# A change to a kernel

A Trainium2 kernel in raw Bass. Each change is traced through the code before it is run; then its result is given, and at the end why.

## The inputs

From the reference program:

~~~python
kernel_name = 'mk_gnn_resnorm_d4_gnn_r8_8fa63c'
~~~

The reference program's inputs, by name, type and shape:

~~~text
x: float32 [6250, 128]
src: int32 [106250]
dst: int32 [106250]
edge_attr_128: float32 [106250, 128]
edge_attr_16: float32 [106250, 16]
edge_attr_64: float32 [106250, 64]
L0_gnn_eps: float32 [4]
L0_gnn_W1: float32 [4, 128, 128]
L0_gnn_b1: float32 [4, 128]
L0_gnn_bn1_g: float32 [4, 128]
L0_gnn_bn1_b: float32 [4, 128]
L0_gnn_W2: float32 [4, 128, 128]
L0_gnn_b2: float32 [4, 128]
L0_gnn_bn2_g: float32 [4, 128]
L0_gnn_bn2_b: float32 [4, 128]
L0_gnn_obn_g: float32 [4, 128]
L0_gnn_obn_b: float32 [4, 128]
L0_gnn_ln_g: float32 [128]
L0_gnn_ln_b: float32 [128]
L0_gnn_fp_W1: float32 [128, 256]
L0_gnn_fp_b1: float32 [256]
L0_gnn_fp_ln1_g: float32 [256]
L0_gnn_fp_ln1_b: float32 [256]
L0_gnn_fp_W2: float32 [256, 128]
L0_gnn_fp_b2: float32 [128]
L0_gnn_fp_ln2_g: float32 [128]
L0_gnn_fp_ln2_b: float32 [128]
L1_gnn_W_S_w: float32 [128, 128]
L1_gnn_W_S_b: float32 [128]
L1_gnn_W_T_w: float32 [128, 128]
L1_gnn_W_T_b: float32 [128]
L1_gnn_T_w: float32 [128, 64]
L1_gnn_T_b: float32 [128]
L2_gnn_We: float32 [16, 128]
L2_gnn_be: float32 [128]
L2_gnn_W1: float32 [4, 128, 128]
L2_gnn_b1: float32 [4, 128]
L2_gnn_W2: float32 [4, 128, 128]
L2_gnn_b2: float32 [4, 128]
L2_gnn_gamma: float32 [4, 128]
L2_gnn_beta: float32 [4, 128]
L3_gnn_WQ: float32 [128, 128]
L3_gnn_WK: float32 [128, 128]
L3_gnn_WV: float32 [128, 128]
L3_gnn_WE: float32 [128, 128]
L3_gnn_bn_gamma: float32 [128]
L3_gnn_bn_beta: float32 [128]
~~~

## The kernel

This version passes the check below. Parts that the changes do not touch are left out, as marked.

~~~python
from contextlib import ExitStack
import numpy as np
import concourse.bass as bass
from concourse import mybir
F32, I32, U8, U16 = mybir.dt.float32, mybir.dt.int32, mybir.dt.uint8, mybir.dt.uint16
BF16 = mybir.dt.bfloat16
ALU, ACT = mybir.AluOpType, mybir.ActivationFunctionType
PE_E, DVE_E, SP_E = mybir.EngineType.PE, mybir.EngineType.DVE, mybir.EngineType.SP
ds = bass.ds
N, E, D = 6250, 106250, 128
P = 128
LAYERS = 4
# ... lines 13 to 19 stand in the diff
PER = 4
RING = 4
COLS = -(-E // (P * PER * RING)) * PER * RING
E_PAD = COLS * P
LOADS = COLS // PER // RING
NT = 125
NTILES = N // NT
BKT = NTILES + 1
NODES_PAD = BKT * P
UNIT = 4
GSLOTS = P * UNIT
GROUPS = ((E + (UNIT - 1) * NTILES * NTILES) // UNIT + NTILES * (P - 1)) // P + 1
Q = 8
COPIES = 16
TRIPS = -(-GROUPS // (2 * Q)) * 2
GROUPS = TRIPS * Q
UNITS = GROUPS * P
SLOTS = UNITS * UNIT
SURE = E // GSLOTS
GCOLS = -(-GROUPS // P)
HB = 8
PIECES = 8
PGROUPS = GROUPS // PIECES
ATRIPS = GROUPS // RING
assert E_PAD - E <= GSLOTS and GROUPS % PIECES == 0 and GROUPS % RING == 0 and TILES * P // NT == NTILES
MAGIC = 12582912.0
FIFTHS = 5
FIFTH_W = NTILES // FIFTHS * D
EARLY = NTILES * (D - NT)
assert N <= NODES_PAD - EARLY
BLK = 2 * NT
NBLK = N // BLK
SLOTS_PS = 5
SWEEPS = NBLK // SLOTS_PS
AX = A64 + 2
REC = 328
AT_EH, AT_EA, AT_A64, AT_META = 0, D, 2 * D, 2 * D + AX
MSG_W = UNIT * D
XT, HT, AC, NA, RE = range(5)
SUMS_W = D + HEADS
def weight_columns():
    at, where = 0, {}
    for name, width in (("w1", LAYERS * D), ("w2", LAYERS * D), ("v1", LAYERS * D), ("v2", LAYERS * D),
                        ("f1", 2 * D), ("f2", 2 * D), ("ws", D), ("wt", D), ("we", D), ("kv", 2 * D), ("q", D)):
        where[name] = at
# ... lines 65 to 145 left out
    def link(self, ins):
        self.mark(ins)
        self.wait()
# ... lines 149 to 153 left out
def program(nc, A):
    ctx = ExitStack()
    with ctx:
# ... lines 157 to 164 left out
        node_row = {w: nc.dram_tensor(f"node_row_{w}", [UNITS], I32) for w in "ds"}
# ... lines 166 to 168 left out
        dst_tile_row = nc.dram_tensor("dst_tile_row", [E_PAD], U8).ap()
        ea_units = nc.dram_tensor("ea_units", [UNITS, MSG_W], F32).ap()
        table = {"out": A["out"], "kv": nc.dram_tensor("kv_table", [N, 2 * D], F32).ap()}
        rec_units = rec.rearrange("(u j) w -> u (j w)", j=UNIT)
        rec_gpj = rec[0:SLOTS, :].rearrange("(g p j) w -> p g j w", p=P, j=UNIT)
        node_bytes = {w: node_row[w].bitcast(U8).ap() for w in "ds"}
# ... lines 175 to 179 left out
        node = {w: sb(f"node_{w}", [P, GROUPS * UNIT], U8) for w in "ds"}
        unit_at = {w: sb(f"unit_at_{w}", [P, GROUPS], I32) for w in "ds"}
# ... lines 182 to 184 left out
        gath = sb("gath", [P, Q, MSG_W])
        onehot = sb("onehot", [P, RING, GSLOTS])
        row_b = sb("row_b", [P, 2 * Q // RING, RING * GSLOTS], U8)
# ... lines 188 to 190 left out
        part = sb("part", [P, 1])
# ... lines 192 to 198 left out
        shift = sb("shift", [P, NTILES])
        eps1 = sb("eps1", [P, LAYERS])
        ps = ctx.enter_context(nc.psum_tensor("ps", [P, 8, 512], F32))
        def T(b, n=N, rows_=P):
            return big[0:rows_, b * NODES_PAD:b * NODES_PAD + n]
        def nat(b, w=D):
            return big[0:NT, b * NODES_PAD:b * NODES_PAD + NTILES * w].rearrange("p (t w) -> p t w", w=w)
        def weight(name, off=0, width=D):
            return weights[:, W_AT[name] + off:W_AT[name] + off + width]
        def row(name, width=D):
            name, l = name if isinstance(name, tuple) else (name, 0)
            at = R_AT[name] + l * D
            return rows[0:NT, at:at + width]
        def feat(name):
            return feats[:, C_AT[name]:C_AT[name] + 1]
        at = [0]
        def part_of_big(shape, start=None):
            if start is not None:
                at[0] = start
            n = int(np.prod(shape[1:]))
            v = big[0:shape[0], at[0]:at[0] + n]
            at[0] += n
            assert at[0] <= 5 * NODES_PAD
            if len(shape) == 5:
                v = v.rearrange("p (a b c d) -> p a b c d", a=shape[1], b=shape[2], c=shape[3])
            elif len(shape) == 4:
                v = v.rearrange("p (a b c) -> p a b c", a=shape[1], b=shape[2])
            elif len(shape) == 3:
                v = v.rearrange("p (a b) -> p a b", a=shape[1])
            return v
        meta_e = part_of_big([P, COLS, 3], HT * NODES_PAD).bitcast(I32)
        tiles_of_e = part_of_big([P, 2, COLS])
        tile_f = {w: tiles_of_e[:, k, :] for k, w in enumerate("ds")}
        oh_e = part_of_big([P, RING * PER * BKT]).bitcast(BF16)\
            .rearrange("p (r t k b) -> p r t k b", r=RING, t=2, k=PER)
        prod = part_of_big([P, PER, 2, BKT])
        look = part_of_big([P, PER, 2])
        rank_e = part_of_big([P, PER])
        unit_i = part_of_big([P, PER]).bitcast(I32)
        same = part_of_big([P, PER, PER * P])
        earlier = part_of_big([P, PER * P])
        lower = earlier[:, (PER - 1) * P:]
        earlier_ps = ps[:, 1, :]
        before = part_of_big([P, P])
# ... lines 243 to 249 stand in the diff
        blank = part_of_big([P, UNIT, REC], RE * NODES_PAD)
        attr_t = part_of_big([P, RING, PER * P])
        a16_t = gath[0:A16_4, 0:RING, 0:P]
        key_i = {w: part_of_big([P, COLS]).bitcast(I32) for w in "ds"}
        key_f = part_of_big([P, COLS])
        assert at[0] <= 5 * NODES_PAD
        rec_r = part_of_big([P, RING, PER, REC], XT * NODES_PAD)
        bucket = part_of_big([P, COLS])
        assert at[0] <= HT * NODES_PAD
        small = gath[:, 4:8, :].rearrange("p a b -> p (a b)")
        sm_at = [0]
        def of_small(shape):
            n = int(np.prod(shape[1:]))
            v = small[0:shape[0], sm_at[0]:sm_at[0] + n]
            sm_at[0] += n
            assert sm_at[0] <= 4 * MSG_W
            return v if len(shape) == 2 else v.rearrange("p (a b) -> p a b", a=shape[1])
        hist_u, hist_in, pre = (of_small([BKT, 2, BKT]) for _ in range(3))
        base_u = of_small([BKT, 2, BKT])
        quad, some, blank_f = (of_small([BKT, BKT]) for _ in range(3))
        groups_of = of_small([BKT, 2])
        start_of = of_small([BKT, 2])
        groups_b = of_small([BKT, 2, P])
        starts_row = of_small([P, 2, BKT])
        le = of_small([P, BKT])
        col_part = of_small([P, GCOLS])
        tiles_f = of_small([P, 2, GCOLS])
        last_f = of_small([1, BKT])
        trash_at = of_small([P, 1])
        blank_at = sb("blank_at", [BKT, BKT], I32)
        tiles_i = sb("tiles_i", [P, 5, GCOLS], I32)
        oh_h = onehot[:, :, :].rearrange("p a b -> p (a b)")[:, 0:2 * 2 * HB * BKT]\
            .rearrange("p (r t k b) -> p r t k b", r=2, t=2, k=HB)
        keys_t = gath[:, 0, 0:P].bitcast(U16).rearrange("p (b e) -> p b e", b=2)
        dst_tiles_t = gath[:, 0, P:P + P // 2].bitcast(U8).rearrange("p (b e) -> p b e", b=2)
        src_v = gath[:, 1:3, :].rearrange("p a b -> p (a b)")[:, 0:COLS].bitcast(I32)
        meta_in = part_of_big([P, GROUPS, UNIT, 4], HT * NODES_PAD).bitcast(I32)
        pair = part_of_big([P, GROUPS, 2], AC * NODES_PAD).bitcast(I32)
        group_at = part_of_big([P, GROUPS]).bitcast(I32)
        pair_to = part_of_big([P, GROUPS]).bitcast(I32)
        pair_blank = row_b[:, 0:2, :].rearrange("p a b -> p (a b)")[:, 0:GROUPS * 8].bitcast(I32)\
            .rearrange("p (g w) -> p g w", w=2)
        att_re = part_of_big([P, Q // 2, UNIT * REC], RE * NODES_PAD)
        att_gath = gath[:, :, :].rearrange("p r f -> p (r f)")[:, 0:(Q // 2 - 1) * UNIT * REC]\
# ... lines 294 to 299 left out
        ea_r = part_of_big([P, Q, MSG_W], HT * NODES_PAD)
# ... lines 301 to 304 left out
        kv_r = part_of_big([P, RING, PER, 2 * D], NA * NODES_PAD)
        eh_r = part_of_big([P, RING, PER, D])
# ... lines 307 to 317 left out
        keys_in, vals_in, loaded = sem("keys_in"), sem("vals_in"), sem("loaded")
        consts, pool_step = sem("consts"), sem("pool_step")
        dve_chain, score_chain = sem("dve_chain"), sem("score_chain")
        blank_made, zeroed, tail_blank = sem("blank_made"), sem("zeroed"), sem("tail_blank")
        keys_made, keys_turned, keys_kept, keys_out = sem("keys_made"), sem("keys_turned"), sem("keys_kept"), sems("keys_out", 2)
# ... lines 323 to 329 left out
        att_in, att2_in, key_in, rec_out = sems("att_in"), sems("att2_in"), sems("key_in"), sems("rec_out")
        tile_in = sems("tile_in")
# ... lines 332 to 399 left out
            return ps[:, SLOTS_PS + j % HIDDEN_PS, 0:BLK]
        def tiles_of(engine, which, g, count_):
            return nc.values_load_multi_w_load_instructions(
                tile_at[0:1, which, ds(g, count_)], engines=[engine], min_val=0,
                max_val=NTILES * SUMS_W if which == ATT_D else NODES_PAD - P,
                skip_runtime_bounds_check_because="they are tile numbers times a width")[1]
        SUM_D, SUM_S, NAT_D, NAT_S, ATT_D = range(5)
        own = {"sum": ("s", NAT_S, "d", SUM_D), "msg": ("s", NAT_S, "d", SUM_D), "attr": ("d", NAT_D, "s", NAT_S)}
        PASSES = ("sum",) * LAYERS + ("attr",) + ("msg",) * LAYERS
        unit_ring = gath[:, :, :].rearrange("p r (k f) -> p r k f", f=D)
        def units_of(way, g):
            if way == "attr":
                return rec[ds(g * GSLOTS, GSLOTS), AT_EA:AT_EA + D].rearrange("(p j) w -> p j w", j=UNIT)
            return msg_units[ds(g * P, P), :].rearrange("p (j w) -> p j w", j=UNIT)
        @block.sync
        def _(sp):
            def setup(n):
                for w, name in (("d", "dst"), ("s", "src")):
                    sp.dma_start(key_i[w], A[f"{name}_key"]).then_inc(keys_in, 16)
                sp.dma_start(src_v, A["src_val"]).then_inc(vals_in, 16)
                for dst, src in ((weights[:, :], A["weights"]), (feats[:, :], A["feats"]),
                                 (rows[:, :], A["rows"].partition_broadcast(P)),
                                 (attr_w[:, :], A["attr_w"]),
                                 (nat(NA), A["x"].rearrange("(t p) w -> p t w", p=NT))):
                    sp.dma_start(dst, src).then_inc(loaded, 16)
                sp.wait_ge(blank_made, 1)
                sp.dma_start(rec_units[SURE * P:UNITS + P, :].rearrange("(g p) w -> p g w", p=P),
                             blank.rearrange("p j w -> p (j w)").unsqueeze(1)
                             .to_broadcast([P, GROUPS + 1 - SURE, UNIT * REC])).then_inc(tail_blank, 16)
                sp.dma_start(pair_s[0:UNITS, :].rearrange("(p g) w -> p (g w)", p=P), pair_blank.rearrange("p g w -> p (g w)"))\
                  .then_inc(zeroed, 16)
                sp.dma_start(msg_units[UNITS:UNITS + P, :].rearrange("p (j w) -> p j w", j=UNIT), blank[:, :, 0:D])\
                  .then_inc(zeroed, 16)
            def prepare():
                sp.wait_ge(rows_made, 1)
                with nc.allow_non_contiguous_dma(reason="a few hundred values"):
                    sp.dma_start(tile_row.rearrange("a k p -> p a k"), tiles_i[:, :, :]).then_inc(rows_moved, 16)
                sp.wait_ge(tail_blank, 16)
                with sp.Fori(0, BKT) as i:
                    c = sp.value_load(last_at[0:1, ds(i, 1)], min_val=0, max_val=UNITS - P)
                    sp.dma_start(rec_units[ds(c, P), :], blank.rearrange("p j w -> p (j w)")).then_inc(last_blank, 16)
                sp.wait_ge(rows_moved, 16)
                sp.dma_start(tile_at[:, :, :], tile_row.rearrange("a k p -> a (k p)")[:, 0:GROUPS].unsqueeze(0))\
                  .then_inc(rows_moved, 16)
# ... lines 444 to 450 stand in the diff
                    for q in range(RING):
                        if not first:
                            sp.wait_ge(ranked, RING * i + q - RING + 1)
# ... lines 454 to 469 stand in the diff
            def metadata(n):
                for k in range(PIECES):
                    g = slice(k * PGROUPS, (k + 1) * PGROUPS)
                    for j in range(UNIT):
                        sp.dma_start(meta_in[:, g, j, :], rec_gpj[:, g, j, AT_META:AT_META + 4].bitcast(I32))\
                          .then_inc(meta_loaded[k], 16)
                sp.dma_start(T(XT), A["x_t"]).then_inc(src_in, 16)
                with nc.allow_non_contiguous_dma(reason="one word of each unit"):
                    sp.wait_ge(pair_made, PIECES)
                    sp.dma_start(node_row["d"].ap().rearrange("(g p) -> p g", p=P),
                                 node["d"][:, :].bitcast(I32)).then_inc(rows_out, 16)
                sp.wait_ge(pair_out, 16 * GROUPS)
                sp.dma_start(pair, pair_s[0:UNITS, :].rearrange("(a b) w -> a b w", a=P)).then_inc(pair_in, 16)
                sp.wait_ge(words_made, 1)
                sp.dma_start(node_row["s"].ap().rearrange("(a b) -> a b", a=P), group_at).then_inc(rows_out, 16)
                sp.wait_ge(rows_out, 32)
                sp.wait_ge(src_in, 16)
                sp.nop(nofuse=True).then_inc(stage_done, 1)
            def edges(n, way, l):
                w = own[way][0]
                base, laps_before = n["edges"] * GROUPS, n["edges"] * TRIPS
                if way == "attr":
                    sp.wait_ge(ea_kept, 16 * COPIES)
                def lap(i, first, last):
                    for h in range(2):
                        for q in range(Q):
                            g = i * (2 * Q) + h * Q + q
                            sp.wait_ge(evicted, base + g + 1)
                            sp.dma_start(units_of(way, g), unit_ring[:, q, :, :]).then_inc(stored[q], 16)
                laps(sp, TRIPS // 2, lap)
                if n["edges"] == 0:
                    units_by = pair_s[0:UNITS, :].rearrange("(g p) w -> p g w", p=P)
                    with nc.allow_non_contiguous_dma(reason="one word of each unit"):
                        sp.dma_start(node["s"][:, :].bitcast(I32), units_by[:, :, 0]).then_inc(src_in, 16)
                        sp.dma_start(unit_at["s"][:, :], units_by[:, :, 1]).then_inc(src_in, 16)
                if way == "sum":
                    for k in range(l * COPIES // LAYERS, (l + 1) * COPIES // LAYERS):
                        u = slice(k * UNITS // COPIES, (k + 1) * UNITS // COPIES)
                        sp.dma_start(ea_units[u, :].rearrange("u (j w) -> u j w", j=UNIT),
                                     rec[u.start * UNIT:u.stop * UNIT, AT_EA:AT_EA + D]
                                     .rearrange("(u j) w -> u j w", j=UNIT)).then_inc(ea_kept, 16)
                if way == "msg":
                    before_it = n["edges", way]
                    def load_ea(i, first):
# ... lines 514 to 518 left out
            def attn(n):
                def load_row(i, q):
                    sp.dma_start(row_b[:, q // RING, q % RING * GSLOTS:(q % RING + 1) * GSLOTS],
                                 node_bytes["d"][ds((i * Q + q) * GSLOTS, GSLOTS)].partition_broadcast(P))\
# ... lines 523 to 540 left out
        def _(pool):
            def setup(n):
                pool.iota(iota[:, :], [[1, P]], base=0, channel_multiplier=0,
                          allow_small_or_imprecise_dtypes=True).then_inc(consts, 1)
                pool.iota(part[:, :], [[0, 1]], base=0, channel_multiplier=1,
# ... lines 546 to 614 left out
        def _(pe):
# ... lines 616 to 623 left out
                    pe.transpose(ps[0:w, 1 + b % 2, P:2 * P], tile_f["d"][:, b * P:b * P + w], ident[:, :])\
                      .then_inc(keys_turned, 1)
                def trip(i, first):
                    for r in range(2):
                        pe.wait_ge(hist_hot, 2 * i + r + 1)
                        for k in range(HB):
                            last = pe.matmul(ps[0:BKT, 0, 0:BKT], oh_h[:, r, 0, k, :], oh_h[:, r, 1, k, :],
                                             start=first and r == 0 and k == 0, stop=True, skip_group_check=True)
                        last.then_inc(hist_read, 1)
                rolled(pe, COLS // HB // 2, trip)
                pe.wait_ge(table_step, 1)
                pe.transpose(ps[0:BKT, 3, 0:BKT], hist_u[:, 0, :], ident[0:BKT, 0:BKT]).then_inc(table_sums, 1)
                pe.wait_ge(table_step, 2)
                for w in range(2):
                    pe.matmul(ps[:, 4, w * 64:w * 64 + BKT], groups_b[:, w, :], before[0:BKT, 0:BKT], start=True, stop=True)
                pe.matmul(ps[:, 4, 128:128 + BKT], groups_b[:, 0, :], ident[0:BKT, 0:BKT], start=True, stop=True)
                pe.matmul(ps[0:BKT, 5, 0:2], before[0:BKT, 0:BKT], groups_of[:, :], start=True, stop=True)\
                  .then_inc(table_sums, 1)
                pe.wait_ge(table_step, 3)
                pe.transpose(ps[0:BKT, 6, 0:BKT], base_u[:, 1, :], ident[0:BKT, 0:BKT]).then_inc(table_sums, 1)
                pe.wait_ge(keys_kept, -(-COLS // P))
                pe.matmul(run, ident[0:BKT, 0:BKT], quad[:, :], start=True, stop=True).then_inc(run_ready, 1)
            def scatter(n):
                def lap(i, first, last_lap):
                    for q in range(RING):
                        g, r = RING * i + q, q % 2
                        pe.wait_ge(pair_hot, g + 1)
                        pe.wait_ge(tab_kept, g + 1)
                        for k in range(PER):
                            last = pe.matmul(run, oh_e[:, q, 0, k, :], oh_e[:, q, 1, k, :], start=False, stop=True,
                                             skip_group_check=True)
                        last.then_inc(run_ready, 1)
                        pe.wait_ge(turned, g + 1)
                        if not (first and q < 2):
                            pe.wait_ge(looked, g - 1)
                        for k in range(PER):
                            last = pe.matmul(ps[:, 3 * r, k * 2 * BKT:(k + 1) * 2 * BKT], turned_e[:, r, k * P:(k + 1) * P],
                                             tab[:, r, :], start=True, stop=True)
                        last.then_inc(look_ready, 1)
                        pe.wait_ge(att_in[q], 16 * (1 + PER) * (i + 1))
                        if not first or q >= 2:
                            pe.wait_ge(rec_ready, g - 1)
                        for k in range(PER):
                            c = slice(k * P, (k + 1) * P)
# ... lines 668 to 674 stand in the diff
                base, laps_before = n["edges"] * GROUPS, n["edges"] * TRIPS
                def rows_of(i, first, last):
                    at_ = tiles_of(PE_E, nat_row, i * Q, Q)
                    for q in range(Q):
                        g, r = i * Q + q, q % RING
                        pe.wait_ge(row_hot, base + g + 1)
                        if not (first and q < RING):
                            pe.wait_ge(evicted, base + g - RING + 1)
                        for j in range(UNIT):
                            c = slice(j * P, (j + 1) * P)
                            for b in (NA * NODES_PAD, REST, LOW):
                                ins = pe.matmul(ps[:, r, c], hots_t[0:NT, r, c], upper[0:NT, ds(at_[q] + b, D)],
                                                start=b == NA * NODES_PAD, stop=b == LOW)
                        ins.then_inc(rows_mm, 1)
                pe.wait_ge(low_cut, FIFTHS * (n["edges"] + 1))
                laps(pe, TRIPS, rows_of)
                def sums(i, first, last):
                    for q in range(Q):
                        g, r = i * Q + q, q % RING
                        pe.wait_ge(onehot_ready, base + g + 1)
                        if way == "msg":
                            pe.wait_ge(msg_ready, n["edges", way] * GROUPS + g + 1)
                        else:
                            pe.wait_ge(gathered[q], 16 * (laps_before + i + 1))
                        if not (first and q < RING):
                            pe.wait_ge(seg_added, base + g - RING + 1)
                        for j in range(UNIT):
                            if way == "attr":
                                x = att_slot(q)[:, j * REC + AT_EA:j * REC + AT_EA + D + AX]
                                ins = pe.matmul(ps[0:NT, RING + r, 0:D + AX], hots[:, r, j, :], x,
                                                start=j == 0, stop=j == UNIT - 1)
                            else:
                                ins = pe.matmul(ps[:, RING + r, 0:NT], unit_ring[:, q, j, :], hots[:, r, j, :],
                                                start=j == 0, stop=j == UNIT - 1)
                        ins.then_inc(seg_done, 1)
                laps(pe, TRIPS, sums)
            def attn(n):
                def q_of(g, q, at_):
                    pe.wait_ge(q_hot, g + 1)
                    for k in range(PER):
                        last = pe.matmul(ps[:, 6 + q % 2, k * P:(k + 1) * P], oht_r[0:NT, q % 2, k, :],
                                         big[0:NT, ds(at_ + RE * NODES_PAD, P)], start=True, stop=True)
                    last.then_inc(q_rows, 1)
                def sums(g, q):
# ... lines 719 to 836 left out
        def _(act):
            def buckets(n):
                for b in range(-(-COLS // P)):
                    w = min(P, COLS - b * P)
                    act.wait_ge(keys_turned, b + 1)
                    if b >= 2:
                        act.wait_ge(keys_out[b % 2], 32 * (b // 2))
# ... lines 844 to 846 left out
                    cols = slice(b * P * P, b * P * P + w * P)
                    act.dma_start(key_row[cols].rearrange("(c p) -> c p", p=P), keys_t[0:w, b % 2, :])\
                       .then_inc(keys_out[b % 2], 16)
                    act.dma_start(dst_tile_row[cols].rearrange("(c p) -> c p", p=P), dst_tiles_t[0:w, b % 2, :])\
                       .then_inc(keys_out[b % 2], 16)
            def scatter(n):
# ... lines 853 to 857 left out
                def load_a64(g, q, trip):
                    if trip is not None:
                        act.wait_ge(rec_out[q], 16 * PER * trip)
                    act.dma_start(rec_r[:, q, :, AT_A64:AT_A64 + A64],
                                  A["attr64"].rearrange("(c p) w -> p c w", p=P)[:, ds(g * PER, PER), :])\
# ... lines 863 to 889 left out
            def edges(n, way, l):
                w = own[way][0]
                base, laps_before = n["edges"] * GROUPS, n["edges"] * TRIPS
                def load_rows(i, k, w=w):
                    act.dma_start(row_b[0:P:32, k, :],
                                  node_bytes[w][ds(i * (2 * Q * GSLOTS) + k * RING * GSLOTS, RING * GSLOTS)]
                                  .partition_broadcast(P // 32)).then_inc(row_in[k], 16)
# ... lines 897 to 1018 left out
                            act.wait_ge(mm_full, base + SLOTS_PS * i + s + 1)
                            act.activation(T(to)[:, ds(s * BLK + i * (SLOTS_PS * BLK), BLK)], ps[:, s, 0:BLK],
                                           ACT.Copy).then_inc(mm_free, 1)
                def fifth(i, first):
                    for k in range(FIFTH):
                        t = big[0:NT, ds(b * NODES_PAD + k * w + i * (FIFTH * w), w)]
                        last = act.activation(t, t, ACT.Identity, bias=shift[0:NT, ds(i * FIFTH + k, 1)],
                                              scale=scale[0:NT, ds(i * FIFTH + k, 1)])
                    last.then_inc(ln_part, 1)
                    if not first:
                        out(i - 1)
                rolled(act, 5, fifth)
                out(4)
                if to is not None:
                    act.wait_ge(mm_free, base + NBLK)
                if to is not None or tab is not None:
                    end_of(n, tab)
            def conv(n, l):
                for j in range(NBLK):
                    act.wait_ge(hidden_full, n["conv"] * NBLK + j + 1)
                    act.activation(T(HT)[:, j * BLK:(j + 1) * BLK], hid(j), ACT.Silu,
                                   bias=feat(f"v_b1{l}")).then_inc(hidden_free, 1)
            def linear_nat(n, terms, w, bias, dst, tab):
                if tab is None:
                    if bias == "f_b2":
                        for p in MOST, REST:
                            act.dma_start(nat(HT)[p], A["x"].rearrange("(t p) w -> p t w", p=NT)[p]).then_inc(io_done, 16)
                    return
                for i in range(5):
                    act.wait_ge(mm_free, n["blocks"] * NBLK + SLOTS_PS * (i + 1))
                    for p in MOST, REST:
                        act.dma_start(table[tab][i * FIFTH * NT:(i + 1) * FIFTH * NT, :].rearrange("(t p) w -> p t w", p=NT)[p],
                                      nat(dst, w)[p, i * FIFTH:(i + 1) * FIFTH, :]).then_inc(io_done, 16)
                act.wait_ge(io_done, 2 * 16 * (n["io"] + 5))
                act.nop(nofuse=True).then_inc(stage_done, 1)
            def load_x(n, b):
                act.wait_ge(io_done, 2 * 16 * (n["io"] + 1))
                act.nop(nofuse=True).then_inc(stage_done, 1)
            walk(act, buckets=buckets, scatter=scatter, edges=edges, attn=attn, linear=linear, to_nat=to_nat, to_t=to_t,
                 norm_apply=norm_apply, norm_linear=norm_linear, norm_out=norm_out, layer_norm=layer_norm,
                 attend=attend, conv=conv, linear_nat=linear_nat, load_x=load_x)
        @block.vector
        def _(dve):
            ch, sch = Chain(dve, dve_chain), Chain(dve, score_chain)
            def setup(n):
# ... lines 1064 to 1069 stand in the diff
                dve.memset(big[0:NT, NA * NODES_PAD + NTILES * D:(NA + 1) * NODES_PAD], 0.0)
                dve.memset(row_b[:, :, :].rearrange("p a b -> p (a b)")[:, GROUPS * 8:].bitcast(I32), 0)
                dve.memset(pair_blank[:, :, 0], -1)
                dve.memset(pair_blank[:, :, 1], UNITS)
                ch.link(dve.tensor_scalar(trash_at, part[:, :], float(UNITS), None, ALU.add))
                dve.memset(blank[:, :, AT_META + 1:AT_META + 3].bitcast(I32), 255)
                dve.tensor_copy(blank[:, :, AT_META + 3].bitcast(I32), trash_at.to_broadcast([P, UNIT])).then_inc(blank_made, 1)
                dve.nop(nofuse=True).then_inc(stage_done, 1)
            def buckets(n):
                dve.wait_ge(keys_in, 32)
                for w in "ds":
                    t = tile_f[w]
                    ch.link(dve.tensor_copy(key_f, key_i[w]))
                    ch.link(dve.tensor_scalar(t, key_f, 1.0 / NT, -0.5 * (NT - 1) / NT, ALU.mult, ALU.add))
                    ch.link(dve.tensor_scalar(t, t, MAGIC, None, ALU.add))
                    ch.link(dve.tensor_scalar(t, t, -MAGIC, None, ALU.add))
                    ch.link(dve.scalar_tensor_tensor(meta_e[:, :, 2 if w == "d" else 1], t, -float(NT), key_f,
                                                     ALU.mult, ALU.add))
                dve.scalar_tensor_tensor(bucket, tile_f["d"], 64.0, tile_f["s"], ALU.mult, ALU.add).then_inc(keys_made, 1)
                def trip(i, first):
                    for r in range(2):
                        if not first:
                            dve.wait_ge(hist_read, 2 * i + r - 1)
                        for k, w in enumerate("ds"):
                            last = dve.tensor_tensor(
                                oh_h[:, r, k, :, :], iota[:, 0:BKT].unsqueeze(1).to_broadcast([P, HB, BKT]),
                                tile_f[w][:, ds((2 * i + r) * HB, HB)].unsqueeze(2).to_broadcast([P, HB, BKT]), ALU.is_equal)
                        last.then_inc(hist_hot, 1)
                rolled(dve, COLS // HB // 2, trip)
                dve.wait_ge(hist_read, COLS // HB)
                u = hist_u[:, 0, :]
                ch.link(dve.tensor_scalar(u, ps[0:BKT, 0, 0:BKT], 1.0 / UNIT, 0.5 * (UNIT - 1) / UNIT, ALU.mult, ALU.add))
                ch.link(dve.tensor_scalar(u, u, MAGIC, None, ALU.add))
                dve.tensor_scalar(u, u, -MAGIC, None, ALU.add).then_inc(table_step, 1)
                dve.wait_ge(table_sums, 1)
                ch.link(dve.tensor_copy(hist_u[:, 1, :], ps[0:BKT, 3, 0:BKT]))
                for w in range(2):
                    ch.link(dve.tensor_tensor_scan(hist_in[:, w, :], ones[0:BKT, 0:BKT], hist_u[:, w, :], 0.0,
                                                   ALU.mult, ALU.add))
                ch.mark(dve.tensor_tensor(pre[:, :, :], hist_in[:, :, :], hist_u[:, :, :], ALU.subtract))
                ch.link(dve.tensor_scalar(groups_of[:, :], hist_in[:, :, BKT - 1], 1.0 / P, 0.5 * (P - 1) / P,
                                          ALU.mult, ALU.add))
                ch.link(dve.tensor_scalar(groups_of[:, :], groups_of[:, :], MAGIC, None, ALU.add))
                ch.link(dve.tensor_scalar(groups_of[:, :], groups_of[:, :], -MAGIC, None, ALU.add))
                for w in range(2):
                    last = dve.tensor_scalar(groups_b[:, w, :], ones[0:BKT, :], groups_of[:, w:w + 1], None, ALU.mult)
                last.then_inc(table_step, 1)
                dve.wait_ge(table_sums, 2)
                ch.link(dve.tensor_scalar(start_of[:, :], ps[0:BKT, 5, 0:2], float(P), None, ALU.mult))
                for w in range(2):
                    ch.link(dve.tensor_scalar(base_u[:, w, :], pre[:, w, :], start_of[:, w:w + 1], None, ALU.add))
                dve.tensor_scalar(quad[:, :], base_u[:, 0, :], float(UNIT), None, ALU.mult).then_inc(table_step, 1)
                ch.link(dve.tensor_copy(starts_row[:, :, :], ps[:, 4, 0:128].rearrange("p (w b) -> p w b", b=64)[:, :, 0:BKT]))
                for c in range(GCOLS):
                    ch.link(dve.tensor_scalar(col_part[:, c:c + 1], part[:, :], float(c * P), None, ALU.add))
                    for w in range(2):
                        ch.link(dve.tensor_scalar(le[:, :], starts_row[:, w, :], col_part[:, c:c + 1], 0.0, ALU.is_le,
                                                  ALU.add, accum_out=tiles_f[:, w, c:c + 1]))
                dve.tensor_scalar(tiles_i[:, 0:2, :], tiles_f[:, :, :], -1.0, float(NT), ALU.add, ALU.mult)
                dve.tensor_scalar(tiles_i[:, 2:4, :], tiles_f[:, :, :], -1.0, float(D), ALU.add, ALU.mult)
                ch.mark(dve.tensor_scalar(tiles_i[:, 4, :], tiles_f[:, 0, :], -1.0, float(SUMS_W), ALU.add, ALU.mult))
                ch.link(dve.tensor_tensor(last_f[:, :], starts_row[0:1, 0, :], ps[0:1, 4, 128:128 + BKT], ALU.add))
                ch.link(dve.tensor_scalar(last_f[:, :], last_f[:, :], -1.0, 0.0, ALU.add, ALU.max))
                dve.tensor_scalar(last_at[:, :], last_f[:, :], float(P), None, ALU.mult).then_inc(rows_made, 1)
                tr = trash_at[0:BKT, 0:1]
                ch.mark(dve.tensor_scalar(some[:, :], hist_u[:, 0, :], 1.0, None, ALU.min))
                ch.link(dve.scalar_tensor_tensor(blank_f[:, :], hist_u[:, 0, :], -1.0, base_u[:, 0, :], ALU.add, ALU.add))
                ch.link(dve.tensor_scalar(blank_f[:, :], blank_f[:, :], tr, None, ALU.subtract))
                ch.link(dve.tensor_tensor(blank_f[:, :], blank_f[:, :], some[:, :], ALU.mult))
                ch.mark(dve.tensor_scalar(blank_at[:, :], blank_f[:, :], tr, None, ALU.add))
                dve.wait_ge(table_sums, 3)
                for k in range(2):
                    last = dve.tensor_tensor(tab[:, k, BKT:2 * BKT], ps[0:BKT, 6, 0:BKT], base_u[:, 0, :], ALU.subtract)
                ch.link(last)
                dve.wait_ge(vals_in, 16)
                dve.tensor_copy(meta_e[:, :, 0], src_v).then_inc(stage_done, 1)
# ... lines 1146 to 1152 stand in the diff
                        dve.wait_ge(run_ready, g - RING + 2)
                    dve.tensor_tensor(oh_e[:, q, :, :, :],
                                      iota[:, 0:BKT].unsqueeze(1).unsqueeze(1).to_broadcast([P, 2, PER, BKT]),
                                      tiles_of_e[:, :, ds(g * PER, PER)].unsqueeze(3).to_broadcast([P, 2, PER, BKT]),
                                      ALU.is_equal).then_inc(pair_hot, 1)
                def turn(g, q, trip, fresh):
# ... lines 1159 to 1165 stand in the diff
                    for q in range(RING):
                        g = i * RING + q
                        if first and q == 0:
                            hot(0, 0, True)
                            hot(1, 1, True)
                            turn(0, 0, 0, True)
                        if not (last_lap and q >= RING - 2):
                            hot(g + 2, (q + 2) % RING, first and q < 2)
                        if not (last_lap and q == RING - 1):
                            turn(g + 1, (q + 1) % RING, i + (q + 1) // RING, first and q == 0)
                        dve.wait_ge(key_in[q], 16 * (i + 1))
                        for k in range(PER):
                            last = dve.scalar_tensor_tensor(same[:, k, 0:(k + 1) * P], key_b[:, q, 0:(k + 1) * P],
                                                            bucket[:, ds(g * PER + k, 1)], earlier_ps[:, (PER - 1 - k) * P:],
                                                            ALU.is_equal, ALU.mult, accum_out=rank_e[:, k:k + 1])
                        last.then_inc(ranked, 1)
                        dve.wait_ge(look_ready, g + 1)
                        dve.tensor_tensor(prod, ps[:, 3 * (q % 2), 0:PER * 2 * BKT].rearrange("p (k t b) -> p k t b", k=PER, t=2),
                                          oh_e[:, q, 1, :, :].unsqueeze(2).to_broadcast([P, PER, 2, BKT]), ALU.mult)\
                           .then_inc(looked, 1)
                        dve.wait_ge(looked, g + 1)
                        ch.link(dve.tensor_reduce(look.rearrange("p k t -> p (k t)"), prod.rearrange("p k t b -> p (k t) b"),
                                                  mybir.AxisListType.X, ALU.add))
                        dve.wait_ge(ranked, g + 1)
                        if not first:
                            dve.wait_ge(rec_out[q], 16 * PER * i)
                        ch.link(dve.tensor_tensor(idx_ring[:, q, :], look[:, :, 0], rank_e[:, :], ALU.add))
                        ch.link(dve.tensor_single_scalar(unit_i[:, :], idx_ring[:, q, :], 2, ALU.arith_shift_right))
                        ch.mark(dve.tensor_tensor(rec_r[:, q, :, AT_META + 3].bitcast(I32), unit_i[:, :], look[:, :, 1], ALU.add))
                        ch.wait()
                        dve.nop(nofuse=True).then_inc(placed, 1)
                laps(dve, LOADS, lap)
                ch.leave(LOADS, 4 * RING)
            def metadata(n):
                pair_b = pair.rearrange("p g w -> p (g w)").bitcast(U8).rearrange("p (g w) -> p g w", w=8)
                for k in range(PIECES):
                    g = slice(k * PGROUPS, (k + 1) * PGROUPS)
                    s = slice(k * PGROUPS * UNIT, (k + 1) * PGROUPS * UNIT)
                    dve.wait_ge(meta_loaded[k], 16 * UNIT)
                    ch.link(dve.tensor_copy(unit_at["d"][:, g], meta_in[:, g, 0, 3]))
                    if k == 0:
                        dve.wait_ge(pool_step, 5)
                    ch.link(dve.scalar_tensor_tensor(pair_to[:, g], unit_at["d"][:, g], float(UNITS), group_at[:, g],
                                                     ALU.is_ge, ALU.mult))
# ... lines 1210 to 1215 left out
                dve.tensor_copy(group_at.bitcast(U8).rearrange("p (g w) -> p g w", w=UNIT), pair_b[:, :, 0:UNIT])\
                   .then_inc(words_made, 1)
            def edges(n, way, l):
# ... lines 1219 to 1226 left out
                def row_hots(i, first, last):
                    for h in range(2):
                        for q in range(Q):
# ... lines 1230 to 1238 left out
                            dve.tensor_scalar(hots_t[0:NT, r, :].rearrange("p (j u) -> p j u", u=P),
                                              row_b[0:NT, k, q % RING * GSLOTS:(q % RING + 1) * GSLOTS]
                                              .rearrange("p (u j) -> p j u", j=UNIT), part[0:NT, 0:1], None,
                                              ALU.is_equal).then_inc(row_hot, 1)
# ... lines 1243 to 1261 left out
                def one_hots(g, r, fresh):
                    if not fresh:
                        dve.wait_ge(seg_done, base + g - RING + 1)
                    dve.tensor_tensor(hots[:, r, :, :], iota_ps.unsqueeze(1).to_broadcast([P, UNIT, NT]),
                                      node[w][:, ds(g * UNIT, UNIT)].unsqueeze(2).to_broadcast([P, UNIT, NT]),
                                      ALU.is_equal).then_inc(onehot_ready, 1)
# ... lines 1268 to 1309 left out
            def attn(n):
                lag = 3
                ch.link(dve.memset(big[:, HT * NODES_PAD:HT * NODES_PAD + BKT * SUMS_W], 0.0))
                def q_one_hots(i, q):
                    dve.wait_ge(q_row_in[q], 16 * (i + 1))
                    dve.tensor_scalar(oht_r[0:NT, q % 2, :, :],
                                      row_b[0:NT, q // RING, q % RING * GSLOTS:(q % RING + 1) * GSLOTS]
                                      .rearrange("p (u j) -> p j u", j=UNIT), part[0:NT, 0:1], None,
                                      ALU.is_equal).then_inc(q_hot, 1)
# ... lines 1319 to 1515 left out
            def attend(n):
# ... lines 1517 to 1525 left out
                with dve.Fori(0, SWEEPS) as i:
                    ch.trip(i, SLOTS_PS)
                    for s in range(SLOTS_PS):
                        cols = ds(s * BLK + i * (SLOTS_PS * BLK), BLK)
                        dve.wait_ge(mm_full, base + SLOTS_PS * i + s + 1)
                        dve.tensor_tensor(T(RE)[:, cols], T(XT)[:, cols], ps[:, s, 0:BLK], ALU.add).then_inc(mm_free, 1)
                        dve.wait_ge(mm_free, base + SLOTS_PS * i + s + 1)
                        ch.mark(dve.bn_stats(stats[:, ds(s * 6 + i * (SLOTS_PS * 6), 6)], T(RE)[:, cols]))
# ... lines 1534 to 1540 left out
def kernel(**inputs):
# ... lines 1542 to 1559 left out
    attr16 = np.zeros((A16 + 1, E_PAD), np.float32)
    attr16[:A16, :E] = g["edge_attr_16"].T
    attr16[A16] = 1.0
    arrays = {
# ... lines 1564 to 1568 left out
        "attr16_t": attr16,
# ... lines 1570 to 1581 left out
        "ea_w": np.concatenate([l2["We"], l2["be"][None]]),
    }
    nc = bacc.Bacc("TRN2", target_bir_lowering=False, num_devices=1)
    A = {k: nc.dram_tensor(f"in_{k}", v.shape, mybir.dt.from_np(v.dtype), kind="ExternalInput").ap()
         for k, v in arrays.items()}
    A["out"] = nc.dram_tensor("out", (N, D), F32, kind="ExternalOutput").ap()
    program(nc, A)
    r = run_bass_kernel_spmd(nc, [{f"in_{k}": np.ascontiguousarray(v) for k, v in arrays.items()}], core_ids=[0])
    return r.results[0]["out"]
~~~

## The check

Each version is built for the chip and then run in the instruction-level simulator with its race detector on. The run must end, and the outputs must be finite and agree with the reference within bounds. A version can fail by a data race, a semaphore race, a deadlock, NaN or inf, wrong values, a read of memory that it has not written, or a refusal by the build. The simulator fills memory that was never written with NaN and refuses most reads of bytes that still belong to an earlier tile.

## Change 1, to the kernel above

~~~diff
--- before.py
+++ after.py
@@ -13,7 +13,7 @@
 HEADS = 8
 DH = D // HEADS
 A16, A64 = 16, 64
-A16_4 = 4 * (A16 + 1)
+A16_4 = 4 * A16 + 1
 EPS = 1e-5
 ATTN_EPS = 1e-6
 TILES = -(-N // P)
@@ -243,7 +243,7 @@
         ones = part_of_big([P, P])
         tab = part_of_big([BKT, 2, 2 * BKT])
         turned_e = part_of_big([BKT, 2, PER * P])
-        tile_b = part_of_big([BKT, RING, PER * P // 4]).bitcast(U8)
+        tile_b = part_of_big([64, RING, PER * P // 4]).bitcast(U8)
         key_b = part_of_big([P, RING, PER * P // 2]).bitcast(U16)
         a16_w = part_of_big([A16_4, PER, D])
         assert at[0] <= NA * NODES_PAD
@@ -444,7 +444,8 @@
             def scatter(n):
                 prepare()
                 for k in range(PER):
-                    sp.dma_start(a16_w[k * (A16 + 1):(k + 1) * (A16 + 1), k, :], A["ea_w"]).then_inc(loaded, 16)
+                    sp.dma_start(a16_w[k * A16:(k + 1) * A16, k, :], A["ea_w"][0:A16, :]).then_inc(loaded, 16)
+                    sp.dma_start(a16_w[PER * A16:A16_4, k, :], A["ea_w"][A16:A16 + 1, :]).then_inc(loaded, 16)
                 sp.wait_ge(keys_out[0], 32 * 4)
                 sp.wait_ge(keys_out[1], 32 * 3)
                 def trip(i, first):
@@ -454,16 +455,16 @@
                             sp.wait_ge(turned, RING * i + q - RING + 1)
                             sp.wait_ge(rec_mm, RING * i + q - RING + 1)
                         cols = ds((i * RING + q) * PER * P, PER * P)
-                        sp.dma_start(tile_b[:, q, :], dst_tile_row[cols].partition_broadcast(BKT)).then_inc(tile_in[q], 16)
+                        sp.dma_start(tile_b[:, q, :], dst_tile_row[cols].partition_broadcast(64)).then_inc(tile_in[q], 16)
                         sp.dma_start(key_b[:, q, :], key_row[cols].partition_broadcast(P)).then_inc(key_in[q], 16)
                         sp.dma_start(attr_t[:, q, :], A["attr128_t"][:, cols]).then_inc(att_in[q], 16)
                         for k in range(PER):
-                            sp.dma_start(a16_t[k * (A16 + 1):(k + 1) * (A16 + 1), q, :],
-                                         A["attr16_t"][:, ds(((i * RING + q) * PER + k) * P, P)]).then_inc(att_in[q], 16)
+                            sp.dma_start(a16_t[k * A16:(k + 1) * A16, q, :],
+                                         A["attr16_t"][0:A16, ds(((i * RING + q) * PER + k) * P, P)]).then_inc(att_in[q], 16)
                 rolled(sp, LOADS, trip)
                 sp.wait_ge(rows_moved, 32)
                 sp.wait_ge(zeroed, 16 * 2)
-                sp.wait_ge(loaded, 16 * (5 + PER))
+                sp.wait_ge(loaded, 16 * (5 + 2 * PER))
                 for q in range(RING):
                     sp.wait_ge(rec_out[q], 16 * PER * LOADS)
                 sp.nop(nofuse=True).then_inc(stage_done, 1)
@@ -668,7 +669,7 @@
                             pe.matmul(ps[:, 4 + r, c], attr_t[:, q, c], weight("we"), start=True, stop=True)
                         pe.matmul(ps[:, 6 + r, :], a16_t[:, q, :], a16_w.rearrange("p k d -> p (k d)"), start=True, stop=True)\
                           .then_inc(rec_mm, 1)
-                pe.wait_ge(loaded, 16 * (5 + PER))
+                pe.wait_ge(loaded, 16 * (5 + 2 * PER))
                 laps(pe, LOADS, lap)
             def edges(n, way, l):
                 _, nat_row, _, _ = own[way]
@@ -1064,6 +1065,7 @@
                 dve.wait_ge(consts, 6)
                 ch.mark(dve.memset(blank, 0.0))
                 ch.link(dve.memset(a16_w, 0.0))
+                dve.memset(a16_t[PER * A16:A16_4, :, :], 1.0)
                 dve.memset(one[:, :], 1.0)
                 dve.memset(rec_r[:, :, :, AT_A64 + A64:AT_META], 1.0)
                 dve.memset(rec_r[:, :, :, AT_META + 4:REC], 0.0)
@@ -1146,7 +1148,7 @@
             def scatter(n):
                 dve.wait_ge(keys_kept, -(-COLS // P))
                 ch.link(dve.tensor_copy(earlier_ps, earlier))
-                dve.wait_ge(loaded, 16 * (5 + PER))
+                dve.wait_ge(loaded, 16 * (5 + 2 * PER))
                 ch.link(dve.tensor_scalar(eps1[:, :], rows[:, R_AT["eps"]:R_AT["eps"] + LAYERS], 1.0, None, ALU.add))
                 def hot(g, q, fresh):
                     if not fresh:
@@ -1159,7 +1161,7 @@
                     dve.wait_ge(tile_in[q], 16 * (trip + 1))
                     if not fresh:
                         dve.wait_ge(look_ready, g - 1)
-                    dve.tensor_scalar(turned_e[:, q % 2, :], tile_b[:, q, :], part[0:BKT, 0:1], None, ALU.is_equal)\
+                    dve.tensor_scalar(turned_e[:, q % 2, :], tile_b[0:BKT, q, :], part[0:BKT, 0:1], None, ALU.is_equal)\
                        .then_inc(turned, 1)
                 def lap(i, first, last_lap):
                     ch.trip(i, 4 * RING)
~~~

### Trace

Step 1. The hunks in order.
- `A16_4` goes from 4*17 = 68 to 4*16+1 = 65. It sizes `a16_t` (view of `gath`) and `a16_w` (in `big`).
- `tile_b` goes from `BKT` = 51 partitions to 64, with the same columns.
- SP `scatter`: each k now has two `a16_w` loads, rows 16k..16k+15 and the bias row 64. Both increment `loaded`.
- SP `trip`: `tile_b` is broadcast to 64 partitions, and `a16_t` loads cover 16 rows each with no ones row.
- The `loaded` waits on SP, PE and DVE become 16*(5+2*PER) = 208.
- DVE `setup`: new `dve.memset(a16_t[PER * A16:A16_4, :, :], 1.0)`.
- DVE `turn`: reads `tile_b[0:BKT, q, :]`.

Step 2. Shapes. `a16_w` is [65, 4, 128] and `a16_t` is [65, 4, 128]. The matmul `ps[:, 6 + r, :]` contracts 65 rows of `a16_t[:, q, :]` with `a16_w` flattened to 512 columns, one PSUM bank of fp32. That is legal. `part_of_big` advances by free size only, so every later offset in `big` stays where it was.

Step 3. `tile_b`. Can partitions 51..63 hit something live? The columns belong to `tile_b` alone within the scatter carve, between `turned_e` and `key_b`. The reader takes `[0:BKT]`, starts at partition 0 like `part[0:BKT, 0:1]`, and waits `tile_in[q]` at 16*(trip+1) with one DMA per trip. Trip 0 needs 16, a middle trip 26 needs 432, the last trip 51 needs 832 (`LOADS` = 52). The refill waits `turned` at RING*i+q-3, for i=1, q=0 the value 1, so turn 0 has read slot 0. The counts agree.

Step 4. `a16_w`. Are all entries written? DVE clears the tensor in `setup` through `ch.link(dve.memset(a16_w, 0.0))`, which waits for completion. The loads then put rows 0..15 in block k=0, 16..31 in k=1, 32..47 in k=2, 48..63 in k=3, and row 64 in each of the four blocks. `ea_w` has `We` followed by `be`, so index 16 is the bias. These loads come after `prepare()` has waited `rows_made`, which DVE raises in `buckets`, well after the memset. The layout is block-diagonal with one shared bias row.

Step 5. `loaded` counts. `setup` issues five DMAs (weights, feats, rows, attr_w, x), giving 80. Scatter adds eight, giving 128 more. The sum is 208, equal to 16*(5+8). The three printed waits match. Waits on `loaded` in left-out lines cannot be judged.

Step 6. `att_in[q]` per trip: one `attr_t` load, four `a16_t` loads and, on the same semaphore, whatever the left-out lines add. The number of `a16_t` loads stays at four, and PE still waits 16*(1+PER)*(i+1). Rows 0..63 of slot q are loaded, row 64 is not touched by SP in scatter. The ones row therefore depends wholly on the memset in `setup`.

Step 7. Who else writes partition 64 of `gath[0:65, 0:4, 0:128]` between the memset and scatter? `MSG_W` = 512.
- `src_v = gath[:, 1:3, :]` flattened, `[:, 0:COLS]`. `COLS` = ceil(106250/2048)*16 = 52*16 = 832. It covers slot 1 columns 0..511 and slot 2 columns 0..319 on all 128 partitions.
- `keys_t = gath[:, 0, 0:P]`, all 128 partitions of slot 0 columns 0..127.
- `dst_tiles_t` covers slot 0 columns 128..191, outside `a16_t`.
- `small` covers slots 4..7, outside `a16_t`.
So the memset target overlaps `src_v` at partition 64, slots 1 and 2, columns 0..127, and `keys_t` at slot 0.

Step 8. Is the `src_v` write ordered with the memset? SP `setup` issues `sp.dma_start(src_v, A["src_val"]).then_inc(vals_in, 16)` as its third DMA, with no preceding wait. SP's first wait is `sp.wait_ge(blank_made, 1)`, later in program order. DVE `setup` waits `consts` at 6, then its own chain for the blank and `a16_w` memsets, then issues the memset. `consts` is incremented by Pool iotas on printed lines. DVE's only printed wait on `vals_in` is `dve.wait_ge(vals_in, 16)` near the end of `buckets`, long after. In the other direction, SP does not wait for any DVE work before issuing `src_v`. Could an omitted Pool line order it? It would have to make a `consts` increment wait for the `src_v` DMA, for instance on `vals_in`; the printed iotas show no such wait, and the old code needed none. The DMA and the memset both write `gath[64, 1, 0:128]` and `gath[64, 2, 0:128]`, with neither ordered before the other. The Trainium skill's architecture page says engines run in parallel and synchronize only through semaphores, so two unsynchronized writers are a hazard.

Step 9. Does a later value fault exist even on a lucky schedule? If the DMA lands first, the memset puts 1.0 bits over source values at partition 64, and `dve.tensor_copy(meta_e[:, :, 0], src_v)` carries 256 wrong entries. If the memset lands first, the source integers replace the ones in slots 1 and 2. In slot 0, `keys_t[0:w, b % 2, :]` is the transposed-key buffer with w up to 128, filled in `buckets` from row 0 upward (its store is printed, the writer line is left out), so partition 64 loses its ones there too. Only slot 3 keeps them. The bias would be scaled by key or index bits as fp32. The old code reloaded the ones row by DMA every trip, which hid this.

Step 10. Remaining places. The new memset starts at partition 64 for one partition, fp32 in SBUF, which raises no alignment trouble. It is not given to `ch`; it finishes in DVE order before the later links, and scatter comes after stages. The 1-row DMAs are contiguous. The raised `loaded` waits are met by the loads counted in step 5, so no deadlock appears.

Step 11. Ranking. The unordered pair of step 8 is in `setup`, the first stage, and does not depend on the schedule for its lack of ordering. The wrong values of step 9 would show only later in the run. The forecast is that the race detector objects first, to the `src_v` DMA against the DVE memset of the ones row.

Verdict before the run: it fails with a data race (chance of passing: 3 in 100).

### Result

The version failed with a data race.

~~~text
RaceCondition: Single-core race (core 0)
WRITE(gath) without proper synchronization with prior op WRITE(gath) that updates vals_in to 16, but this WRITE only waited on vals_in >= 0. The prior op is SDMA packets on HWDGE queue of SP (qSPDynamicHW) engines 0,1,2,3,4,5,6,7,8,9,10,11,12,13,14,15 (#2 on engine 0).
Prior Instruction I-54 :  SP DMACopy out=[dt.int32@gath_set+512:[[4096, 128], [1, 832]]] in=[dt.int32@in_src_val_set:[[832, 128], [1, 832]]] queue=qSPDynamicHW mode=Copy oob_is_err=True cce_op=AluOpType.bypass single_packet=False ant_dge_precooked=True  update:S[vals_in]+=16
Current Instruction I-41182 : DVE Memset wait:S[dve_chain]>=2 out=[dt.float32@gath_set+262144:[[4096, 1], [512, 4], [1, 128]]] mode=Const constant=1065353216 
~~~

## Trying a fix

Step 8 found this. Prior I-54 is SP's `src_v` load, raising `vals_in` to 16; current I-41182 is DVE's `memset` of row 64, constant 1065353216 being 1.0, with no `vals_in` wait. Step 9's later `src_v` and `keys_t` overlap also requires moving it past both uses.

~~~diff
--- before.py
+++ after.py
@@ -1066,5 +1066,4 @@
                 ch.mark(dve.memset(blank, 0.0))
                 ch.link(dve.memset(a16_w, 0.0))
-                dve.memset(a16_t[PER * A16:A16_4, :, :], 1.0)
                 dve.memset(one[:, :], 1.0)
                 dve.memset(rec_r[:, :, :, AT_A64 + A64:AT_META], 1.0)
@@ -1151,4 +1150,7 @@
                 dve.wait_ge(loaded, 16 * (5 + 2 * PER))
                 ch.link(dve.tensor_scalar(eps1[:, :], rows[:, R_AT["eps"]:R_AT["eps"] + LAYERS], 1.0, None, ALU.add))
+                dve.wait_ge(keys_out[0], 32 * 4)
+                dve.wait_ge(keys_out[1], 32 * 3)
+                ch.link(dve.memset(a16_t[PER * A16:A16_4, :, :], 1.0))
                 def hot(g, q, fresh):
                     if not fresh:
~~~

By then DVE has waited `vals_in` and copied `src_v`. `keys_kept` at 7 likely covers the `keys_t` writers, and `keys_out` at 128 and 96 covers its four even and three odd stores. The link finishes the ones before the first `pair_hot`, which PE awaits before its matmul. SP touches only rows 0 to 63. One chain increment is added before the laps. The remaining risk is a left-out stage rule or a left-out `loaded` wait; both look unlikely to fail. Chance of passing: 88 in 100.

The patched version passed the check.

The run confirms that the moved `memset` no longer conflicts with the `src_v` load and that values agree; it was not run on a chip. The patch cures the fault and keeps the 65-row layout. It gives up a `setup` clear free of `scatter`: DVE now waits for the `keys_out` stores, as SP does, and for the memset itself. "Likely covers the `keys_t` writers" is a guess at left-out lines. No run tested the two `keys_out` waits alone.

## Why change 1 failed

The deciding rule comes from the message: two writes to the same bytes need an order between them, here a wait on the semaphore of the first. Before the change the ones row came by DMA with each `a16_t` load in `scatter`, after SP's `keys_out` waits.

A chip would be harmed. The engines synchronize only through semaphores, and by the code either order leaves wrong data: source values lost at partition 64, or ones lost in slots 1 and 2.

The trace in hindsight. The forecast was right, and step 8 decided it. The counts hold on recount: 832 columns, 65 rows, `loaded` at 208, 256 overlapped entries. Step 10's "it finishes in DVE order before the later links" is not refuted by the run, but that order lies within DVE and says nothing about SP's DMA. Step 9's second fault, the ones in slot 0 lost to `keys_t`, rests on a left-out writer line; no run showed it. The patched version is built to avoid it, since its memset follows both `keys_out` waits. Step 8's openness about an unseen Pool wait is settled by the message, which finds no order between the pair.

To carry over. When a constant row once loaded with each tile becomes a one-time memset in an aliased scratch buffer, list every view of those bytes. Check that the memset is ordered after every earlier read or write of them through another view, that the first use of the row is ordered after the memset, and that nothing else writes the bytes before the last use of the row.
